# A change to a kernel

A Trainium2 kernel in raw Bass. Each change is traced through the code before it is run; then its result is given, and at the end why.

## The inputs

From the reference program:

~~~python
kernel_name = 'mk_conv_preact_d2_conv_nhwc192_r2_d35baf'
~~~

The reference program's inputs, by name, type and shape:

~~~text
x: float32 [2, 128, 128, 96]
L0_conv_w_qkv: float32 [1, 1, 96, 288]
L0_conv_b_qkv: float32 [288]
L0_conv_w_dw: float32 [3, 3, 1, 288]
L0_conv_b_dw: float32 [288]
L0_conv_temperature: float32 [1, 4, 1, 1]
L0_conv_w_out: float32 [1, 1, 96, 96]
L0_conv_b_out: float32 [96]
~~~

## The kernel

This version passes the check below. Parts that the changes do not touch are left out, as marked.

~~~python
from contextlib import ExitStack
import concourse.bass as bass
from concourse import mybir
ALU = mybir.AluOpType
ACT = mybir.ActivationFunctionType
X = mybir.AxisListType.X
F32 = mybir.dt.float32
F16 = mybir.dt.float16
BF16 = mybir.dt.bfloat16
I32 = mybir.dt.int32
U32 = mybir.dt.uint32
P = 128
B, H, W, C = 2, 128, 128, 96
HEADS = 4
HC = C // HEADS
CV = C + 1
# ... lines 17 to 19 left out
WSCALE = 1024.0
PLANE = W * C
MG = 16
MC = 8
KK = 9
MR = MC * KK
# ... lines 26 to 29 left out
PADW = W + 2
XCR = C + 6
QROWS = 32
NQ = H // QROWS
CK = 3 * MC
CW = 5 * CK
HH = C // 2
SLOTS = 12
SLOT = 8 * PADW
WV = C + 64
MSCALE = 64.0
V_TERMS = ((0, 2, ALU.subtract), (1, 2, ALU.add), (2, 1, ALU.subtract), (3, 1, ALU.subtract))
SLAB = 16
# ... lines 43 to 48 left out
        self.eng, self.sem, self.n = eng, sem, 0
# ... lines 50 to 53 left out
    def then_wait(self, ins):
        self.eng.wait_ge(self.sem, self.done(ins))
def chunk_stats(nc, img, row, stats, q, groups):
    for g in groups:
        last = nc.vector.bn_stats(stats[:, g, bass.ds(q, 1), :].rearrange("p a s -> p (a s)"),
                                  img[:, bass.ds(row, QROWS), GC * g:GC * g + GC])
# ... lines 60 to 107 left out
        last = nc.tensor.matmul(ps_col[0:C, j:j + 1], mom_c[0:1, j, :], k["ident"][0:1, 0:1], start=True, stop=True)
# ... lines 109 to 120 left out
def prepare(nc, k, ins, x, img, att_sems):
    BLOCK = 4 * C
    with ExitStack() as ctx:
        sb = lambda n, s, d: ctx.enter_context(nc.sbuf_tensor(n, s, d))
        psum = lambda n: ctx.enter_context(nc.psum_tensor(n, [P, 512], F32))
        sem = lambda n: ctx.enter_context(nc.semaphore(n))
# ... lines 127 to 148 left out
        ps_w = [psum(f"ps_w{j}_") for j in range(6)]
        weights_in = sem("weights_in")
# ... lines 151 to 162 left out
        def _(sp):
# ... lines 164 to 182 left out
        def _(pool):
# ... lines 184 to 201 left out
                nc.gpsimd.tensor_tensor(k["taps_v"][:, 3 * i:3 * i + 3], tap_sum[:, 2], tap(1)[:, 2], op
                                        ).then_inc(zeroed, 1)
# ... lines 204 to 206 left out
            nc.gpsimd.tensor_tensor(v_bias[:, :], k["taps_v"][:, :], k["w_v"][:, C:CV].to_broadcast([C, 12]), ALU.mult
                                    ).then_inc(zeroed, 1)
            pool.wait_ge(zeroed, DIAG + 1)
            for i, op in ((1, ALU.add), (2, ALU.subtract)):
                at = 3 * i + 1
# ... lines 212 to 216 left out
                last = nc.gpsimd.tensor_copy(k["wv_c"][:, 0, :, first:first + 3], v_const)
# ... lines 218 to 220 left out
                nc.gpsimd.tensor_tensor(k["wv_c"][:, 1, :, first:first + 3], v_const,
                                        k["wv_c"][:, 0, :, first:first + 3], ALU.subtract)
# ... lines 223 to 229 left out
            for j in range(6):
                h, g = divmod(j, 3)
                at = (slice(None), slice(4 * g, 4 * g + 4), slice(C * h, C * h + C))
# ... lines 233 to 259 left out
        def _(dve):
# ... lines 261 to 265 left out
            channel_moments(nc, dve, c, k, part, mom, mom_c, sums, ps_col, att_sems)
        @block.scalar
        def _(act):
            act.dma_start(w_aug[0:C, :], ins["w_qkv"].rearrange("a b c o -> (a b c) o")).then_inc(weights_in, 16)
            act.dma_start(w_aug[C:CV, :], ins["b_qkv"].rearrange("(a o) -> a o", a=1)).then_inc(weights_in, 16)
            act.dma_start(dw[0:KK, :], ins["w_dw"].rearrange("a b c o -> (a b c) o")).then_inc(weights_in, 16)
            act.dma_start(dw[KK:KK + 1, :], ins["b_dw"].rearrange("(a o) -> a o", a=1)).then_inc(weights_in, 16)
            act.dma_start(b_row[:, :], ins["b_dw"].rearrange("(a o) -> a o", a=1)).then_inc(weights_in, 16)
            act.wait_ge(weights_in, 16 * 5)
            nc.scalar.activation(of_half(w_qk[:, :]), by_half(w_aug[:, 0:2 * C]), ACT.Copy)
            nc.scalar.activation(of_half(dw_qk[:, :]), by_half(dw[:, 0:2 * C]), ACT.Copy).then_inc(made, 1)
            for i in range(2):
                nc.scalar.activation(of_half(b_mid[:, i, :]), by_half(b_row[:, 0:2 * C]), ACT.Copy,
                                     scale=(0.5 - i) * WSCALE)
# ... lines 280 to 285 left out
            nc.scalar.activation(w_t[:].rearrange("p h c -> p (h c)"), ps_t[0:C, 0:2 * CV], ACT.Copy).then_inc(made, 1)
            act.wait_ge(made, 2)
            act.wait_ge(zeroed, COMBINED)
            for t in range(12):
                last = nc.scalar.activation(diag_w[:, 0, t, :], k["ident"][0:C, 0:C], ACT.Identity,
                                            scale=taps[:, 0, t:t + 1])
                if t % 4 == 3:
                    last.then_inc(diag_a, 1)
            for j in range(6):
                h, g = divmod(j, 3)
                at = (slice(None), slice(4 * g, 4 * g + 4), slice(C * h, C * h + C))
# ... lines 297 to 299 left out
                nc.scalar.activation(w_32[at], product, ACT.Copy).then_inc(rounded, 1)
            act.wait_ge(split, 6)
            stack_rest(act, wqk_hi, wqk_lo, k["wc"], stacked_c)
            group_stats_root(nc, act, k, sums, mom, att_sems["stat_summed"], att_sems["stat_rooted"])
        @block.tensor
        def _(pe):
# ... lines 306 to 308 left out
            for h in range(3):
                of = w_aug[:, 2 * C:3 * C] if h == 2 else w_qk[:, C * h:C * h + C]
                nc.tensor.transpose(ps_t[0:C, CV * h:CV * h + CV], of, rows(CV))
            for h in range(3):
                of = dw[:, 2 * C:3 * C] if h == 2 else dw_qk[:, C * h:C * h + C]
# ... lines 314 to 316 left out
            for j in range(6):
# ... lines 318 to 325 left out
                if g == 1:
                    for i in range(2):
                        last = nc.tensor.matmul(ps_w[j][0:CV, 3 * C * i:3 * C * i + C], last_c[:, :],
# ... lines 329 to 331 left out
            channel_moments_sums(nc, pe, k, part, mom_c, sums, ps_col, att_sems)
ATT_SEMS = ("stat_ready", "stat_summed", "stat_rooted", "a_dve", "padded", "ones_in", "turned", "normed", "v0_made",
# ... lines 334 to 342 stand in the diff
    AHEAD = 3
    RELOADS = 3
    AGAIN = list(range(16, UNITS - SLOTS)) + list(range(16))
    ORDER = list(range(24, UNITS)) + list(range(UNITS - SLOTS, 24)) + AGAIN
    CHUNKS = (3, 2, 0, 1)
    STRETCHES = ((0, 8), (8, 14), (14, 22), (22, UNITS))
    slot_out = [ORDER[n % SLOTS] % SLOTS for n in range(UNITS)]
    C2 = 2 * C
# ... lines 351 to 357 stand in the diff
        vt = sb("vt", [C, 2, 8, W], F32)
        low = sb("low", [C, 3, 8, PADW], F16)
# ... lines 360 to 364 left out
        qk = sb("qk", [P, 4, 2, 2 * C2], F16)
# ... lines 366 to 368 left out
        inv = sb("inv", [C, 3, 2], F32)
        sc = sb("sc", [HH, 2, HH], F32)
# ... lines 371 to 376 stand in the diff
        wfc = sb("wfc", [XCR, 4, C], F16)
        ps = [psum(f"ps_a{j}_", [P, 2, 512]) for j in range(2)]
        ps_g = psum("ps_g", [P, 512])
        ps_f = psum("ps_s", [P, 512])
        ps_s = ps_f[:, 0:2 * GN].rearrange("p (a g) -> p a g", g=GN)
        ps_w = psum("ps_w", [P, 2, 512])
# ... lines 383 to 389 stand in the diff
        saved = [sems[f"saved{j}"] for j in range(3)]
        spreads = [len(range(j, UNITS, 3)) for j in range(3)]
        in_slot = lambda t, s: t[:, s].rearrange("p i x -> p (i x)")
        flat = lambda t, u: in_slot(t, u % SLOTS)
        dram = lambda t, u: t[:, SLOT * u:SLOT * u + SLOT]
# ... lines 395 to 400 stand in the diff
        taps_of = lambda bank: bank[:, 0:3 * C].rearrange("p (t o) -> p t o", o=C)
        tail_of = lambda bank: bank[:, 3 * C:4 * C]
        PARTS = ((3, 32, 0, 32), (2, 32, 2, 32), (0, 32, 4, 32), (1, 16, 6, 16), (1, 16, 8, 16))
        rows_of = lambda u: slice(0 if u == 0 else 4 * u + 1, min(4 * u + 5, H))
        block = ctx.enter_context(nc.Block())
        @block.sync
        def _(sp):
            def load_stretch(j):
# ... lines 409 to 413 left out
                sp.dma_start(img[:, rows, :], x[b][:, rows, :]).then_inc(rows_ready[j % 2], 16)
            def spread(u):
                sp.wait_ge(lo_done, u + 1)
                lo = lambda c, d: low[32 * c:32 * c + 32, u % 3].rearrange("p i x -> p (i x)")[:, d:SLOT]
                done = parts_in[u % 3]
                sp.dma_start(flat(xa, u)[C:P], lo(0, 0)).then_inc(done, 16)
                sp.dma_start(flat(xb, u)[C:P], lo(1, 0)).then_inc(done, 16)
                for dx in range(3):
                    sp.dma_start(flat(xc, u)[32 * dx:32 * dx + 32, 0:SLOT - dx], lo(2, dx)).then_inc(done, 16)
# ... lines 423 to 427 left out
            def reload(m):
                u, slot, done = AGAIN[m], slot_out[m], parts_in[(UNITS + m) % 3]
                sp.wait_ge(outs, 2 * m + 2)
# ... lines 431 to 433 left out
            sp.dma_start(xc[C:XCR].rearrange("p s i x -> p s (i x)"),
                         k["ones_v"][:, :].unsqueeze(1).to_broadcast([6, SLOTS, SLOT])).then_inc(ones_in, 16)
# ... lines 436 to 448 left out
            def store(j):
# ... lines 450 to 452 left out
                sp.dma_start(x1_rows[:, QROWS * C * q:QROWS * C * (q + 1)],
                             img[:, rows, :].rearrange("p a c -> p (a c)")).then_inc(x1_out, 16)
# ... lines 455 to 462 left out
        def _(pool):
# ... lines 464 to 469 left out
            def v_terms(u, which):
                at, out = 4 * (u % 4), vt[:, u % 2].rearrange("p (j i) x -> p i j x", i=4)
# ... lines 472 to 506 left out
        def _(dve):
# ... lines 508 to 522 left out
            def rows_out(n):
                s = n % 2
                dve.wait_ge(s_made, n + 1)
                nc.vector.tensor_tensor(td[:, s, 1], side[:, s, 0], side[:, s, 1], ALU.subtract).then_inc(d_made, 1)
# ... lines 527 to 540 left out
            def constants(u):
# ... lines 542 to 568 left out
                elif u == 8:
                    nc.vector.tensor_scalar(k["first_part"][:, :], k["second_block"][:, :], -1.0, 1.0 / MC, ALU.mult,
                                            ALU.add)
                    nc.vector.tensor_scalar(k["iota_less"][:, :], k["iota"][:, 0:KK], -float(MC), None, ALU.add)
                    nc.vector.tensor_scalar(k["own_big"][:], k["own"][:, :].unsqueeze(1).to_broadcast([MR, MG, MC]),
                                            BIG, None, ALU.mult)
                elif u == 9:
                    for i in range(SLABS):
# ... lines 577 to 594 stand in the diff
                low_part(u)
            for u in range(UNITS):
                if b == 0:
                    constants(u)
                rows_out(2 * u)
                qk_low(2 * u)
                rows_out(2 * u + 1)
# ... lines 602 to 609 stand in the diff
            both = lambda t: t[0:C, 0, 0:C2].rearrange("p (h o) -> p h o", h=2)
            c.then_wait(nc.vector.tensor_tensor(g_sum[:], gram[:, :, 0:C], gram[:, :, C:C2], ALU.add))
            c.then_wait(nc.vector.tensor_tensor(g_sum[:], both(ps[0]), g_sum[:], ALU.add))
            c.then_wait(nc.vector.tensor_tensor(diag[:], g_sum[:], k["ident"][0:C, 0:C].unsqueeze(1)
                                                .to_broadcast([C, 2, C]), ALU.mult))
# ... lines 615 to 620 left out
            c.then_wait(nc.vector.tensor_tensor(g_sum[:], g_sum[:], inv[:, 2, :].unsqueeze(2).to_broadcast([C, 2, C]),
# ... lines 622 to 634 left out
            for h in range(2):
                of = slice(HH * h, HH * h + HH)
# ... lines 637 to 640 left out
            nc.vector.scalar_tensor_tensor(mix[:, 1, :], ps[0][0:C, 1, 0:C], MSCALE, mix[:, 0, :], ALU.mult,
                                           ALU.subtract).then_inc(mix_lo, 1)
            for r, i in enumerate(LINES):
                taps = slice(3 * i, 3 * i + 3)
                dve.wait_ge(att_act, 3 + 3 * r + 1)
                nc.vector.scalar_tensor_tensor(wfb[0:C, taps, :], taps_of(wide[i])[0:C], 1.0 / MSCALE,
                                               wfa[0:C, taps, :], ALU.mult, ALU.subtract).then_inc(wf_split, 1)
                dve.wait_ge(att_act, 3 + 3 * r + 3)
                c.then_wait(nc.vector.tensor_scalar(wfc[C:XCR, i, :], wfc[C:XCR, i, :], k["minus_low"][C:XCR, 0:1],
                                                    None, ALU.mult))
                nc.vector.scalar_tensor_tensor(wfc[C:XCR, i, :], tail_of(rest[i])[C:XCR], 1.0 / MSCALE,
                                               wfc[C:XCR, i, :], ALU.mult, ALU.add).then_inc(wf_split, 1)
            def outer_rows(n):
                dve.wait_ge(outs, 2 * n + 2)
# ... lines 655 to 657 left out
            def inner_rows(n):
                if n < UNITS - 1:
                    dve.wait_ge(o_t, n + 1)
                else:
# ... lines 662 to 664 left out
                    c.then_wait(nc.vector.tensor_tensor(td[:, n % 2, :, C:C2], m(0), m(1), ALU.subtract))
# ... lines 666 to 675 left out
            def part_sums(j, parts=1):
                e, rows = PARTS[j][2:]
                of, slots = slice(e, e + 2 * parts), k["stats"][:, :, j:j + parts, :]
# ... lines 679 to 730 left out
        def _(act):
            def high(u):
# ... lines 733 to 736 left out
                if u >= SLOTS:
                    act.wait_ge(conv_done, 4 * (u - SLOTS) + 4)
                    act.wait_ge(saved[(u - SLOTS) // 8], 16 * 3 * min(8, UNITS - SLOTS - (u - SLOTS) // 8 * 8))
                nc.scalar.activation(xa[0:C, u % SLOTS, :, 1:W + 1], vt[:, u % 2], ACT.Identity, scale=mom_t[:, 1:2]
                                     ).then_inc(hi_done, 1)
            def duplicate(u):
                act.wait_ge(hi_done, u + 1)
                act.dma_start(flat(xb, u)[0:C], flat(xa, u)[0:C]).then_inc(dup_in[u % 3], 16)
# ... lines 745 to 747 left out
            def norm(u):
# ... lines 749 to 751 left out
                s, at = u % 2, 4 * (u % 4) + 2
# ... lines 753 to 755 left out
                centred(slice(at, at + n), ps_w[0:C, s, 0:n * W]).then_inc(normed, 1)
            def inner(n):
# ... lines 758 to 761 left out
                nc.scalar.activation(side[:, n % 2], ps[n % 2][:, 1, 0:2 * C2].rearrange("p (r o) -> p r o", r=2),
                                     ACT.Copy).then_inc(s_made, 1)
            def qk_high(n):
                act.wait_ge(y_made, n + 1)
# ... lines 766 to 779 stand in the diff
            for u in range(3):
                norm(u)
            act.wait_ge(padded, 2)
# ... lines 783 to 787 left out
            for u in range(UNITS):
# ... lines 789 to 792 left out
                if u + AHEAD < UNITS:
                    duplicate(u + AHEAD)
                inner(2 * u + 1)
# ... lines 796 to 803 stand in the diff
            act.wait_ge(att, 1)
            nc.scalar.activation(inv[:, 1, :], inv[:, 0, :], ACT.Sqrt).then_inc(att_act, 1)
# ... lines 806 to 811 left out
            nc.scalar.activation(mix[:, 0, :], ps[0][0:C, 1, 0:C], ACT.Copy, scale=MSCALE).then_inc(att_act, 1)
            for r, i in enumerate(LINES):
                taps = slice(3 * i, 3 * i + 3)
                act.wait_ge(att_pe, 4 + r)
                nc.scalar.activation(wfa[:, taps, :], taps_of(wide[i]), ACT.Copy, scale=1.0 / MSCALE).then_inc(att_act, 1)
# ... lines 817 to 820 left out
            for n in range(UNITS):
                act.wait_ge(outs, 2 * n + 1)
# ... lines 823 to 827 left out
        def _(pe):
# ... lines 829 to 842 left out
            def conv(out, u, slot, j, lines, wa, wb, wc, ready=None):
                for i in lines:
                    mm = lambda a, w, first, end: nc.tensor.matmul(out(i), a, w, start=first, stop=end)
                    edge = (u == 0 and j == 0 and i == 0) or (u == UNITS - 1 and j == 1 and i == 3)
                    if ready is not None:
                        ready(i)
                    for dx in range(3):
                        mm(xa[:, slot, 4 * j + i, dx:dx + W], wa[:, 3 * i + dx, :], dx == 0, False)
                        mm(xb[:, slot, 4 * j + i, dx:dx + W], wb[:, 3 * i + dx, :], False, False)
                    last = mm(xc[:, slot, 4 * j + i, 0:W], wc[:, i, :], False, not edge)
                    if edge:
                        last = mm(k["edge"][:, :], wc[:, i, :], False, True)
                return last
            PLACE = ((0, 0), (1, 0), (1, 1), (0, 1))
            INNER, OUTER = (1, 2), (0, 3)
            def add_zeros(bank, n):
                for _ in range(n):
                    nc.tensor.matmul(bank[:, 0:2 * C2], k["zeros"][:, 0:P], k["zeros"][:, 0:2 * C2], start=True, stop=True)
            def conv_qk(n):
                bank = ps[n % 2]
                out = lambda i: bank[:, PLACE[i][0], C2 * PLACE[i][1]:C2 * PLACE[i][1] + C2]
                for lines, free in ((INNER, s_made), (OUTER, y_made)):
                    if n >= 2:
                        pe.wait_ge(free, n - 1)
                    conv(out, n // 2, n // 2 % SLOTS, n % 2, lines, k["wa"], k["wb"], k["wc"]).then_inc(conv_done, 1)
# ... lines 868 to 876 left out
            nc.tensor.transpose(ps_w[0:C, 1, 0:W], img[:, 0, :], k["ident"][:, :]).then_inc(turned, 1)
# ... lines 878 to 901 left out
            add_zeros(ps_w[:, 1, :], 4)
            pe.wait_ge(gram_out, 1)
# ... lines 904 to 910 stand in the diff
            last.then_inc(att_pe, 1)
            add_zeros(ps_w[:, 1, :], 13)
# ... lines 913 to 918 left out
            pe.wait_ge(mix_lo, 1)
            def fold(i):
                terms = ((0, 0), (0, 1), (1, 0))
                for dx in range(3):
                    for bank, first in ((wide[i], 0), (rest[i], 32)):
                        for w_, m_ in terms:
                            nc.tensor.matmul(bank[:, C * dx:C * dx + C], k["wv_u"][:, w_, 3 * i + dx, first:first + P],
                                             mix[:, m_, :], start=(w_ == 0 and m_ == 0), stop=(w_ == 1))
                centre = i in (1, 2)
                if centre:
                    for m_ in range(2):
                        nc.tensor.matmul(tail_of(rest[i])[0:XCR], k["last_row"][:, i - 1, :], k["b_split"][:, m_, :],
                                         start=(m_ == 0), stop=False)
                for w_, m_ in terms:
                    last = nc.tensor.matmul(tail_of(rest[i])[0:XCR], k["wv_c"][:, w_, i, :], mix[:, m_, :],
                                            start=(not centre and w_ == 0 and m_ == 0), stop=(w_ == 1))
                last.then_inc(att_pe, 1)
            def at(n, j):
                return lambda i: ps[n % 2][:, PLACE[i][0], C2 * j + C * PLACE[i][1]:C2 * j + C * PLACE[i][1] + C]
            def weights_in(i):
# ... lines 939 to 952 stand in the diff
                for lines, free in ((INNER, o_s), (OUTER, o_a)):
                    if n >= 2:
                        pe.wait_ge(free, n - 1)
                    for j in range(2):
                        last = conv(at(n, j), ORDER[n], slot_out[n], j, lines, wfa, wfb, wfc)
                    last.then_inc(outs, 1)
                if n == 17:
                    pe.wait_ge(pivot_in, 1)
                    nc.tensor.matmul(ps_s[:, 0, :], k["mean_ones"][:, :], part[:, :], start=True, stop=True
                                     ).then_inc(pivot_out, 1)
# ... lines 963 to 969 stand in the diff
    PIECES = C // PIECE
    HALF = PIECE // 2
    UNITS = C // 2
    PER_PIECE = PIECE // 2
    PER_CHUNK = CHUNK // 2
# ... lines 975 to 977 left out
    TCOLS = MG * COLS * CK
    LAG = 2
# ... lines 980 to 986 stand in the diff
            std = sb("std", [P, GN], F32)
            own_w = sb("own_w", [P, 3, C], F32)
            gain = sb("gain", [P, 3, C], F32)
            mean_c = sb("mean_c", [P, C], F32)
            x_sum = sb("x_sum", [P, 2, 16, C], F32)
        part = sb("m_part", [P, 4, GN], F32)
# ... lines 993 to 999 stand in the diff
        mn = sb("mn", [MR, MG], F32)
# ... lines 1001 to 1007 stand in the diff
        (ready, summed, rooted, own, set_up, normed, hi_done, lo_done, turn_hi, turn_lo, out_hi, out_lo, chunk_done,
         f_out, gram_out, post_pe, post_act, picks, picks_spread, pick_pe, gram_out2, next_in,
         next_stats, lo_first, sum_done, *sum_out) = (sems[n] for n in GRAM_SEMS)
        SUM_ROWS, SUM_PART = 8, 16
# ... lines 1012 to 1015 left out
        piece = lambda j: img[:, :, PIECE * j:PIECE * j + PIECE]
# ... lines 1017 to 1021 left out
        def places(u):
            q = min(u // PER_CHUNK, C // CHUNK - 1)
            at = [(q, 2 * u - CHUNK * q)]
# ... lines 1025 to 1027 left out
        def _(sp):
            if b + 1 < B:
                for s_ in att_sems.values():
                    sp.sem_clear(s_)
            def load_next(q):
                if x_after is not None:
                    if q > 0:
                        sp.wait_ge(next_stats, q)
                    sp.dma_start(x_next[:], x_after[:, QROWS * q:QROWS * q + QROWS, :]).then_inc(next_in, 16)
# ... lines 1037 to 1039 left out
            for q in range(NQ):
                rows = slice(QROWS * q, QROWS * q + QROWS)
                sp.dma_start(f_dram[:, QROWS * C * q:QROWS * C * (q + 1)],
                             img[:, rows, :].rearrange("p a c -> p (a c)")).then_inc(f_out, 16)
            if b > 0:
                for q in range(H // SUM_PART):
                    sp.wait_ge(sum_done, (q + 1) * (SUM_PART // SUM_ROWS))
                    sp.dma_start(x1_rows[:, SUM_PART * C * q:SUM_PART * C * (q + 1)],
                                 x_sum[:, q % 2].rearrange("p a c -> p (a c)")).then_inc(sum_out[q % 2], 16)
# ... lines 1049 to 1054 stand in the diff
                for r in range(3):
                    for cols, n in ((slice(2, C - 2), 3.0), (slice(0, C, C - 1), 1.0), (slice(1, C - 1, C - 3), 2.0)):
                        nc.gpsimd.memset(own_w[:, r, cols], (r + 1) * n).then_inc(set_up, 1)
            for s in range(2):
                nc.gpsimd.memset(split[s][:, :, W:XP, :].rearrange("p h x c -> p h (x c)"), 0.0).then_inc(set_up, 1)
                nc.gpsimd.memset(turned_hi[s][0:HM, TCOLS:TCOLS + MC], 0.0).then_inc(set_up, 1)
            for j in range(1, PIECES):
                pool.wait_ge(hi_done, j + 2)
                nc.gpsimd.tensor_tensor(half(j, 1), piece(j), half(j, 0), ALU.subtract).then_inc(lo_done, 1)
        @block.scalar
        def _(act):
            act.wait_ge(ready, 2)
            nc.scalar.activation(mom[:, 1, :], part[:, 1, :], ACT.Sqrt, bias=k["eps"][:, 0:1]).then_inc(rooted, 1)
            def high_first(h):
                act.wait_ge(normed, h + 1)
                cols = slice(HALF * h, HALF * h + HALF)
                nc.scalar.activation(split[0][:, 0, 0:W, cols], img[:, :, cols], ACT.Copy).then_inc(hi_done, 1)
            def high(j):
# ... lines 1073 to 1075 left out
                nc.scalar.activation(half(j, 0), piece(j), ACT.Copy).then_inc(hi_done, 1)
            def out(u):
                act.wait_ge(turn_hi, u + 1)
                for q, col in places(u):
                    if q >= 2:
                        act.wait_ge(chunk_done, q - 1)
# ... lines 1082 to 1090 left out
            for j in (0, 2):
                act.wait_ge(chunk_done, C // CHUNK + j // 2)
# ... lines 1093 to 1095 left out
            for j in range(3):
                n = min(PER, MG - PER * j)
                act.wait_ge(post_pe, j + 1)
                nc.scalar.activation(g_turn[:, PER * j:PER * j + n, :],
                                     ps_t[j][0:MR, 0:n * MR].rearrange("p (g r) -> p g r", r=MR),
                                     ACT.Copy).then_inc(post_act, 1)
        @block.tensor
        def _(pe):
            pe.wait_ge(ready, 1)
# ... lines 1105 to 1114 left out
            def turn(u):
# ... lines 1116 to 1123 left out
                for h, ps, out_, done in ((0, ps_hi, out_hi, turn_hi), (1, ps_lo, out_lo, turn_lo)):
                    if u >= 2:
                        pe.wait_ge(out_, u - 1)
                    for j in range(6):
                        c_, ki = 2 * u + j // 3, j % 3
# ... lines 1129 to 1135 left out
            def gram(m, groups=range(MG)):
                q = min(m // 8, 3)
                s, at = q % 2, 3 * m - CHUNK * q
# ... lines 1139 to 1203 left out
        def _(dve):
# ... lines 1205 to 1243 left out
            def next_share(u):
                q, at = divmod(u, PER_CHUNK)
# ... lines 1246 to 1259 left out
            def sum_rows(t):
                q, at = t * SUM_ROWS // SUM_PART, t * SUM_ROWS % SUM_PART
# ... lines 1262 to 1278 left out
            if b == 0:
                dve.wait_ge(x1_out, 16 * NQ)
# ... lines 1281 to 1294 left out
            for j in (1, 3):
                dve.wait_ge(chunk_done, C // CHUNK + j // 2)
# ... lines 1297 to 1316 left out
            c.then_wait(nc.vector.tensor_tensor(d2[:], d2[:], mn[:, :].unsqueeze(2).to_broadcast([MR, MG, MC]),
# ... lines 1318 to 1322 left out
            c.then_wait(nc.vector.tensor_copy(nnt, ps_a[1][0:MG, 0:MR]))
# ... lines 1324 to 1332 left out
            c.then_wait(nc.vector.tensor_tensor(t1, u, jj_less, ALU.subtract))
            c.then_wait(nc.vector.tensor_scalar(ge, t1, 0.0, None, ALU.is_ge))
            c.then_wait(nc.vector.tensor_scalar(t1, t1, float(KK), None, ALU.add))
            c.then_wait(nc.vector.scalar_tensor_tensor(ku, ge, -float(KK), t1, ALU.mult, ALU.add))
# ... lines 1337 to 1343 left out
            c.then_wait(nc.vector.tensor_tensor(
                both[:], ps_s[:, 0:3 * KK].rearrange("p (v j) -> p v j", j=KK)
# ... lines 1346 to 1352 stand in the diff
    OUTS = 2
    NR = R + 2
# ... lines 1355 to 1357 left out
    with ExitStack() as ctx:
        sb = lambda n, s, d: ctx.enter_context(nc.sbuf_tensor(f"{n}{b}", s, d))
        sem = lambda n: ctx.enter_context(nc.semaphore(f"{n}{b}"))
        if room is not None:
            near = room[:, 0:SLOTS * NR, :].rearrange("p (s r) c -> p s (r c)", s=SLOTS)
            done_rows = room[:, SLOTS * NR:SLOTS * NR + OUTS * R, :].rearrange("p (s r) c -> p s (r c)", s=OUTS)
        else:
# ... lines 1365 to 1371 stand in the diff
        over = sb("over", [P, 2, R, WM], BF16)
        offset = sb("offset", [P, 2], F32)
        if b + 1 < B:
# ... lines 1375 to 1377 left out
        scale = sb("scale", [P, KK], F32)
        index = sb("index", [P, 2, 2, N], I32)
        acc = [ctx.enter_context(nc.psum_tensor(f"acc{s}_{b}", [P, R // BR, 512], F32)) for s in range(2)]
# ... lines 1381 to 1385 left out
        near_in, near2_in, fc_in = ([sem(f"{n}{j}_") for j in range(SLOTS)] for n in ("near_in", "near2_in", "fc_in"))
        stored = [sem(f"stored{j}_") for j in range(OUTS)]
        moved = [sem(f"moved{s}_") for s in range(2)]
# ... lines 1389 to 1392 left out
        after = {i: number[(i, KK - 1)] + 1 for i in range(N)}
        landings = lambda i: 16 * sum(1 if j < 2 else 2 for j in range(i % SLOTS, i + 1, SLOTS))
        last_row = lambda i: min(R * i + R - 1, HM - 1)
        def product_made(eng, n):
            eng.wait_ge(prod_p if on_pool[n] else prod_v, sum(p == on_pool[n] for p in on_pool[:n + 1]))
        def product_inputs(eng, n):
            i, sh = steps[n]
# ... lines 1400 to 1406 stand in the diff
            if n >= PRODS:
                eng.wait_ge(over_done, n - PRODS + 1)
        def product(vec, n):
            i, sh = steps[n]
            s, (dy, dx) = i % SLOTS, TAPS[sh]
            fv = fc[:, s, :].rearrange("p (r c) -> p r c", c=C)[:, :, dx:dx + WM]
            nv = near[:, s, :].rearrange("p (r c) -> p r c", c=C)[:, 2 - dy:2 - dy + R, 0:WM]
            return vec.tensor_tensor(prod[:, n % PRODS], fv, nv, ALU.mult)
        def run(i):
            a = (first_row(i) - (R * i - 2)) * C
            return slice(a, a + (last_row(i) - first_row(i)) * C + WM)
        def part_run(i, h):
            a, mid = run(i).start, run(i).start + HALF * C
            return slice(a, mid) if h == 0 else slice(mid, run(i).stop)
        out_p = out[b].rearrange("y x c -> y (x c)")
        block = ctx.enter_context(nc.Block())
        @block.sync
        def _(sp):
            def load_rows(dst, src, i, sem_):
                sp.dma_start(dst[:, i % SLOTS, :], src[:, R * i * C:(R * i + R) * C]).then_inc(sem_[i % SLOTS], 16)
# ... lines 1427 to 1434 stand in the diff
                        sp.wait_ge(near2_in[i % SLOTS], landings(i))
                    product_made(sp, n - 2)
                    sp.dma_start(near[MC - sh:P:MC, i % SLOTS, run(i)], near2[MC - sh:P:MC, i % SLOTS, run(i)]
                                 ).then_inc(moved[i % 2], 16)
                if sh == 5 and i + 2 < N:
                    if i >= 2:
                        product_made(sp, number[(i - 2, KK - 1)])
                        product_made(sp, number[(i - 2, KK - 2)])
                    load_rows(fc, f_dram, i + 2, fc_in)
                if sh == 4 and i == N - 2 and room is not None:
                    product_made(sp, number[(N - 3, KK - 1)])
                    rows = slice(0, AHEAD_ROWS)
                    sp.dma_start(room[:, rows, :], x[b + 1][:, rows, :]).then_inc(att_sems["rows_ready0"], 16)
                if sh == 7 and i in LAST:
                    sp.wait_ge(stored[i % OUTS], 16 * (i // OUTS))
                    sp.dma_start(done_rows[:, i % OUTS, :], out_p[:, R * i * C:(R * i + R) * C]).then_inc(last_rows, 16)
# ... lines 1451 to 1460 left out
        def _(pool):
# ... lines 1462 to 1477 left out
            for n, (i, sh) in enumerate(steps):
                if sh in (1, 3, 5, 7) and i + 2 < N:
                    product_made(pool, n)
                    if sh == 1 and i + 2 == N - 1:
                        nc.gpsimd.memset(near[:, (i + 2) % SLOTS, R * C:NR * C], 0.0).then_inc(edged, 1)
# ... lines 1483 to 1490 left out
        def _(dve):
# ... lines 1492 to 1500 left out
            c.then_wait(nc.vector.tensor_scalar(scale[:, :], k["second_block"][:, :], pick[:, 1, 2:3], None,
# ... lines 1502 to 1530 left out
        def _(act):
# ... lines 1532 to 1538 left out
            if b + 1 < B:
                group_stats_root(nc, act, k, next_sums, mom, att_sems["stat_summed"], att_sems["stat_rooted"])
            for n, (i, sh) in enumerate(steps):
# ... lines 1542 to 1544 left out
                nc.scalar.activation(rnd_m[:, n % 2], prod[:, n % PRODS], ACT.Identity,
                                     bias=k["plus_round"][:, 0:1], scale=scale[:, sh:sh + 1]).then_inc(rm_done, 1)
# ... lines 1547 to 1554 left out
        def _(pe):
            for n, (i, sh) in enumerate(steps):
                dx = TAPS[sh][1]
                bank = acc[i % 2]
                if sh == 0:
                    if i == 0 and b + 1 < B:
                        channel_moments_sums(nc, pe, k, part, mom_c, next_sums, next_col, att_sems)
                    if i == 1 and b + 1 < B:
                        pe.wait_ge(att_sems["mom_col"], 2)
# ... lines 1564 to 1578 left out
def build(nc, x, w_qkv, b_qkv, w_dw, b_dw, temperature, w_out, b_out, out):
    f_dram = [nc.dram_tensor(f"f_planes{b}", (H, PLANE), F32).ap() for b in range(B)]
    v_dram = [[nc.dram_tensor(f"v_{n}{b}", (r, (H // 4 - SLOTS) * SLOT), F16).ap() for n, r in (("a", P), ("b", P), ("c", C))]
              for b in range(B)]
    x1_rows = [out[b].rearrange("y x c -> y (x c)") for b in range(B)]
    ins = dict(w_qkv=w_qkv, b_qkv=b_qkv, w_dw=w_dw, b_dw=b_dw, temperature=temperature, w_out=w_out, b_out=b_out)
    with ExitStack() as ctx:
        sb = lambda n, s, d: ctx.enter_context(nc.sbuf_tensor(n, s, d))
        k = dict(
# ... lines 1588 to 1598 left out
            wa=sb("wa", [P, 12, 2 * C], F16), wb=sb("wb", [P, 12, 2 * C], F16), wc=sb("wc", [XCR, 4, 2 * C], F16),
            ones_v=sb("ones_v", [6, SLOT], F16), edge=sb("edge", [XCR, W], F16),
            stats=sb("stats", [P, GN, NQ + 1, 6], F32), dev=sb("dev", [P, GN, 2 * NQ], F32),
            wv_u=sb("wv_u", [C, 2, 12, WV], F16), wv_c=sb("wv_c", [C, 2, 4, XCR], F16),
            last_row=sb("last_row", [1, 2, XCR], F16), b_split=sb("b_split", [1, 2, C], F16), minus_low=sb("minus_low", [P, 1], F32),
            mom_t=sb("mom_t", [C, 2], F32), plane_i=sb("plane_i", [P, 1], I32), iota_i=sb("iota_i", [P, 32], I32),
            w_v=sb("w_v", [C, CV], F32), taps_v=sb("taps_v", [C, 12], F32),
            pivot=sb("pivot", [P, GN], F32), sums=sb("sums", [P, 2, 2, GN], F32),
        )
# ... lines 1608 to 1623 stand in the diff
    import numpy as np
    import concourse.bacc as bacc
# ... lines 1626 to 1637 left out
~~~

## The check

Each version is built for the chip and then run in the instruction-level simulator with its race detector on. The run must end, and the outputs must be finite and agree with the reference within bounds. A version can fail by a data race, a semaphore race, a deadlock, NaN or inf, wrong values, a read of memory that it has not written, or a refusal by the build. The simulator fills memory that was never written with NaN and refuses most reads of bytes that still belong to an earlier tile.

## Change 1, to the kernel above

~~~diff
--- before.py
+++ after.py
@@ -334,9 +334,9 @@
             "v_made", "hi_done", "lo_done", "mom_row", "mom_col", "conv_done", "s_made", "t_made", "d_made", "y_made",
             "qk_hi", "qk_lo", "gram_done", "gram_out", "att", "att_pe", "att_act", "wf_split", "pivot_in", "pivot_out",
             "outs", "o_s", "o_t", "o_a", "evac") \
-    + ("laid", "mix_lo") + ("rows_ready0", "rows_ready1", "parts_in0", "parts_in1", "parts_in2", "saved0", "saved1", "saved2",
+    + ("laid", "mix_lo", "v_product") + ("rows_ready0", "rows_ready1", "parts_in0", "parts_in1", "parts_in2", "saved0", "saved1", "saved2",
        "dup_in0", "dup_in1", "dup_in2")
-def attention(nc, b, k, x, img, v_dram, x1_rows, x1_out, sems):
+def attention(nc, b, k, x, img, shared, v_dram, x1_rows, x1_out, sems):
     UNITS = H // 4
     PAIRS = H // 2
     MOVES = 5
@@ -351,7 +351,7 @@
     with ExitStack() as ctx:
         sb = lambda n, s, d: ctx.enter_context(nc.sbuf_tensor(f"{n}{b}", s, d))
         psum = lambda n, s: ctx.enter_context(nc.psum_tensor(f"{n}{b}", s, F32))
-        xa = sb("xa", [P, SLOTS, 8, PADW], F16)
+        xa = shared[:, 0:SLOTS * SLOT].rearrange("p (s i x) -> p s i x", s=SLOTS, i=8)
         xb = sb("xb", [P, SLOTS, 8, PADW], F16)
         xc = sb("xc", [XCR, SLOTS, 8, PADW], F16)
         z = sb("z", [C, 18, W], F32)
@@ -371,6 +371,7 @@
         small = sb("small", [HH, 5, 2], F32)
         probs = sb("probs", [HH, 2, C], F32)
         mix = sb("mix", [C, 2, C], F16)
+        v_w = sb("v_w", [C, 3, C], F32)
         dev_w = (y[:].rearrange("p s r o -> p (s r o)")[:, 0:20 * GN]
                  .rearrange("p (a g e) -> p a g e", a=2, g=GN))
         wfa, wfb = sb("wfa", [P, 12, C], F16), sb("wfb", [P, 12, C], F16)
@@ -383,7 +384,7 @@
         (stat_ready, stat_summed, stat_rooted, dve_own, padded, ones_in, turned, normed, v0_made, v_made, hi_done,
          lo_done, mom_row, mom_col, conv_done, s_made, t_made, d_made, y_made, qk_hi, qk_lo, gram_done, gram_out, att,
          att_pe, att_act, wf_split, pivot_in, pivot_out, outs, o_s, o_t, o_a, evac) = (sems[n] for n in ATT_SEMS[:34])
-        laid, mix_lo = sems["laid"], sems["mix_lo"]
+        laid, mix_lo, v_product = sems["laid"], sems["mix_lo"], sems["v_product"]
         rows_ready = [sems[f"rows_ready{j}"] for j in range(2)]
         parts_in = [sems[f"parts_in{j}"] for j in range(3)]
         dup_in = [sems[f"dup_in{j}"] for j in range(3)]
@@ -395,6 +396,12 @@
         def reloads_seen(m):
             r = (UNITS + m) % 3
             return 16 * MOVES * spreads[r] + 16 * RELOADS * (len(range(r, UNITS + m, 3)) - spreads[r])
+        LAY_FROM = 22
+        def laid_parts(i):
+            u_ = [k["wv_u"][:, s, 3 * i:3 * i + 3, :] for s in range(2)]
+            c_ = [k["wv_c"][:, s, i, 0:C].rearrange("p (d c) -> p d c", d=3) for s in range(2)]
+            return (([t[:, :, 0:C] for t in u_], v_w[:]), ([t[:, :, C:WV] for t in u_], v_w[:, :, 0:WV - C]),
+                    (c_, v_w[:, :, WV - C:C]))
         LINES = (1, 2, 0, 3)
         wide = (ps[1][:, 0, :], ps[1][:, 1, :], ps_w[:, 0, :], ps_w[:, 1, :])
         rest = (ps[0][:, 0, :], ps[0][:, 1, :], ps_g[:, :], ps_f[:, :])
@@ -577,18 +584,17 @@
                         last = nc.vector.tensor_scalar(k["row_base"][:, i:i + 1], k["group_base"][:, :],
                                                        float(first_row(i) * C), None, ALU.add)
                     c.then_wait(last)
-            def lay_low(t):
-                i, d = divmod(t, 3)
-                by = k["taps_v"][:, t:t + 1]
-                dve.wait_ge(laid, t + 1)
-                if t == 0:
+            def lay_product(i):
+                nc.vector.tensor_tensor(v_w[:], k["w_v"][:, 0:C].unsqueeze(1).to_broadcast([C, 3, C]),
+                                        k["taps_v"][:, 3 * i:3 * i + 3].unsqueeze(2).to_broadcast([C, 3, C]), ALU.mult
+                                        ).then_inc(v_product, 1)
+            def lay_low(i):
+                dve.wait_ge(laid, i + 1)
+                if i == 0:
                     nc.vector.scalar_tensor_tensor(k["b_split"][:, 1, :], k["b_out"][:, :], MSCALE,
                                                    k["b_split"][:, 0, :], ALU.mult, ALU.subtract)
-                hi, lo = k["wv_u"][:, 0, t], k["wv_u"][:, 1, t]
-                for to, of, less in ((lo[:, 0:C], slice(0, C), hi[:, 0:C]), (lo[:, C:WV], slice(0, WV - C), hi[:, C:WV]),
-                                     (k["wv_c"][:, 1, i, 32 * d:32 * d + 32], slice(64, C),
-                                      k["wv_c"][:, 0, i, 32 * d:32 * d + 32])):
-                    nc.vector.scalar_tensor_tensor(to, k["w_v"][:, of], by, less, ALU.mult, ALU.subtract)
+                for to, of in laid_parts(i):
+                    nc.vector.tensor_tensor(to[1], of, to[0], ALU.subtract)
             first_terms()
             dve.wait_ge(padded, 2)
             for u in range(AHEAD):
@@ -602,8 +608,10 @@
                 if u + AHEAD < UNITS:
                     low_part(u + AHEAD)
                 qk_low(2 * u + 1)
-                if b == 0 and 10 <= u < 22:
-                    lay_low(u - 10)
+                if b == 0 and LAY_FROM < u <= LAY_FROM + 8 and u % 2 == 0:
+                    lay_low((u - LAY_FROM) // 2 - 1)
+                if b == 0 and LAY_FROM <= u < LAY_FROM + 8 and u % 2 == 0:
+                    lay_product((u - LAY_FROM) // 2)
             dve.wait_ge(gram_out, 1)
             dve.wait_ge(att_pe, 1)
             half = lambda t, h: t[0:C, 0, C * h:C * h + C]
@@ -766,14 +774,12 @@
                 if n >= 4:
                     act.wait_ge(gram_done, n - 3)
                 nc.scalar.activation(qk[:, n % 4, :, 0:C2], y[:, n % 2], ACT.Copy).then_inc(qk_hi, 1)
-            def lay_out(t):
-                i, d = divmod(t, 3)
-                by = k["taps_v"][:, t:t + 1]
-                if t == 0:
+            def lay_out(i):
+                if i == 0:
                     nc.scalar.activation(k["b_split"][:, 0, :], k["b_out"][:, :], ACT.Copy, scale=MSCALE)
-                for to, of in ((k["wv_u"][:, 0, t, 0:C], slice(0, C)), (k["wv_u"][:, 0, t, C:WV], slice(0, WV - C)),
-                               (k["wv_c"][:, 0, i, 32 * d:32 * d + 32], slice(64, C))):
-                    last = nc.scalar.activation(to, k["w_v"][:, of], ACT.Identity, scale=by)
+                act.wait_ge(v_product, i + 1)
+                for to, of in laid_parts(i):
+                    last = nc.scalar.activation(to[0], of, ACT.Copy)
                 last.then_inc(laid, 1)
             act.wait_ge(turned, 1)
             centred(slice(1, 2), ps_w[0:C, 1, 0:W]).then_inc(normed, 1)
@@ -796,8 +802,8 @@
                 if u + AHEAD + 2 < UNITS:
                     norm(u + AHEAD + 2)
                 qk_high(2 * u + 1)
-                if b == 0 and 4 <= u < 16:
-                    lay_out(u - 4)
+                if b == 0 and LAY_FROM < u <= LAY_FROM + 8 and u % 2 == 1:
+                    lay_out((u - LAY_FROM) // 2)
             act.wait_ge(gram_done, PAIRS + 1)
             nc.scalar.activation(gram[:], ps_g[0:C, 0:2 * C2].rearrange("p (h o) -> p h o", h=2), ACT.Copy
                                  ).then_inc(gram_out, 1)
@@ -904,7 +910,7 @@
             for h in range(2):
                 last = nc.tensor.transpose(ps[0][0:C, 0, C * h:C * h + C], gram[:, h, C:C2], k["ident"][0:C, 0:C])
             last.then_inc(att_pe, 1)
-            add_zeros(ps_w[:, 1, :], 15)
+            add_zeros(ps_w[:, 1, :], 12)
             pe.wait_ge(att, 2)
             for h in range(2):
                 last = nc.tensor.transpose(ps[1][0:C, 0, C * h:C * h + C], g_sum[:, h, :], k["ident"][0:C, 0:C])
@@ -939,14 +945,20 @@
                 r = LINES.index(i)
                 pe.wait_ge(att_act, 3 + 3 * (r + 1))
                 pe.wait_ge(wf_split, 2 * (r + 1))
-            for lines in (INNER, OUTER):
-                for i in LINES[0:2] if lines == INNER else LINES[2:4]:
-                    fold(i)
+            def unit(n, lines, ready=None):
                 for j in range(2):
-                    last = conv(at(0, j), ORDER[0], slot_out[0], j, lines, wfa, wfb, wfc,
-                                ready=weights_in if j == 0 else None)
-                last.then_inc(outs, 1)
-            for n in range(1, UNITS):
+                    last = conv(at(n, j), ORDER[n], slot_out[n], j, lines, wfa, wfb, wfc,
+                                ready=ready if j == 0 else None)
+                return last
+            fold(1)
+            fold(2)
+            unit(0, INNER, weights_in).then_inc(outs, 1)
+            fold(0)
+            fold(3)
+            unit(1, INNER)
+            unit(0, OUTER, weights_in).then_inc(outs, 2)
+            unit(1, OUTER).then_inc(outs, 1)
+            for n in range(2, UNITS):
                 if n >= SLOTS:
                     m = n - SLOTS
                     pe.wait_ge(parts_in[(UNITS + m) % 3], reloads_seen(m) + 16 * RELOADS)
@@ -963,7 +975,7 @@
 GRAM_SEMS = ("m_ready", "m_summed", "m_rooted", "m_dve", "m_set_up", "m_normed", "m_hi", "m_lo", "turned_h", "turned_l",
              "out_h", "out_l", "chunk_done", "f_out", "grams_out", "post_pe", "post_act", "picks", "picks_spread",
              "pick_pe", "grams_out2", "next_in", "next_stats", "lo_first", "sum_done", "sum_out0", "sum_out1")
-def motif_grams(nc, b, k, img, x_after, f_dram, x1_rows, x1_out, att_sems, sems):
+def motif_grams(nc, b, k, img, shared, fc_ahead, x_after, f_dram, x1_rows, x1_out, att_sems, sems):
     CHUNK = 24
     COLS = CHUNK + 2
     PIECE = 12
@@ -980,7 +992,7 @@
     with ExitStack() as ctx:
         sb = lambda n, s, d: ctx.enter_context(nc.sbuf_tensor(f"{n}{b}", s, d))
         split = [sb(f"split{s}_", [P, 2, XP, PIECE], F16) for s in range(2)]
-        turned_hi = [sb(f"turned_hi{s}_", [P, TCOLS + 8], F16) for s in range(2)]
+        turned_hi = [shared[:, 0:TCOLS + 8], sb("turned_hi1_", [P, TCOLS + 8], F16)]
         turned_lo = [sb(f"turned_lo{s}_", [P, TCOLS + 8], F16) for s in range(2)]
         x_next = sb("x_next", [P, QROWS, C], F32) if x_after is not None else None
         if b > 0:
@@ -993,7 +1005,9 @@
         mom = sb("m_mom", [P, 2, GN], F32)
         g_half = sb("g_half", [CW, MG, CW], F32)
         g_turn = sb("g_turn", [MR, MG, MR], F32)
-        g_all = sb("g_all", [MR, MG, MR], F32)
+        after_turned = (TCOLS + 8) // 2
+        g_all = (shared[:].bitcast(F32)[0:MR, after_turned:after_turned + MG * MR]
+                 .rearrange("p (g r) -> p g r", g=MG))
         blk = sb("blk", [MR, MG, MC], F32)
         tmp = sb("tmp", [MR, MG, MC], F32)
         d2 = sb("d2", [MR, MG, MC], F32)
@@ -1001,7 +1015,9 @@
         nnt, eq2 = (g_half[0:MG, j, 0:MR] for j in range(2))
         sel = g_half[0:MG, 2, 0:6 * KK].rearrange("p (v j) -> p v j", j=KK)
         block_picks = sb("block_picks", [MG, 3, KK], F32)
-        both = sb("both", [P, 2, 3, KK], F32)
+        after_all = after_turned + MG * MR
+        both = (shared[:].bitcast(F32)[:, after_all:after_all + 6 * KK]
+                .rearrange("p (h v j) -> p h v j", h=2, v=3))
         bank = [ctx.enter_context(nc.psum_tensor(f"ps_m{j}_{b}", [P, 512], F32)) for j in range(8)]
         acc, ps_hi, ps_lo = bank[0:4], bank[4:6], bank[6:8]
         ps_s, ps_t, ps_a = bank[7], bank[4:7], bank[0:2]
@@ -1049,6 +1065,10 @@
                 for done in sum_out:
                     sp.wait_ge(done, 16 * (H // SUM_PART // 2))
             sp.wait_ge(f_out, 16 * NQ)
+            sp.wait_ge(chunk_done, 3)
+            fc = shared[:].bitcast(F32)[:, 0:2 * SLAB * C].rearrange("p (s e) -> p s e", s=2)
+            for i in range(2):
+                sp.dma_start(fc[:, i, :], f_dram[:, SLAB * i * C:SLAB * (i + 1) * C]).then_inc(fc_ahead, 16)
         @block.gpsimd
         def _(pool):
             if b > 0:
@@ -1346,7 +1366,7 @@
                 .unsqueeze(1).to_broadcast([P, 2, 3, KK]),
                 k["own_block"][:].unsqueeze(2).to_broadcast([P, 2, 3, KK]), ALU.mult))
             c.then_wait(nc.vector.tensor_reduce(k["pick"][:], both[:], X, ALU.add))
-def motif_terms(nc, b, k, x, room, f_dram, out, gram_sems, att_sems):
+def motif_terms(nc, b, k, x, room, shared, fc_ahead, f_dram, out, gram_sems, att_sems):
     R = SLAB
     N = SLABS
     SLOTS = 4
@@ -1365,7 +1385,7 @@
             near = sb("near", [P, SLOTS, NR * C], F32)
             done_rows = sb("done_rows", [P, OUTS, R * C], F32)
         near2 = sb("near2", [P, SLOTS, NR * C], F32)
-        fc = sb("fc", [P, SLOTS, R * C], F32)
+        fc = shared[:].bitcast(F32)[:, 0:SLOTS * R * C].rearrange("p (s e) -> p s e", s=SLOTS)
         prod = sb("prod", [P, PRODS, R, WM], F32)
         rnd_m = sb("rnd_m", [P, 2, R, WM], F32)
         rnd = sb("rnd", [P, RNDS, R, WM], F32)
@@ -1400,7 +1420,10 @@
             s = i % SLOTS
             if sh == 0:
                 eng.wait_ge(near_in[s], landings(i))
-                eng.wait_ge(fc_in[s], 16 * (i // SLOTS + 1))
+                if i < 2:
+                    eng.wait_ge(fc_ahead, 32 * (b + 1))
+                else:
+                    eng.wait_ge(fc_in[s], 16 * ((i - 2) // SLOTS + 1))
                 eng.wait_ge(edged, 2 if i == N - 1 else 1)
             else:
                 eng.wait_ge(moved[i % 2], 16 * (8 * (i // 2) + sh))
@@ -1427,8 +1450,6 @@
             if b + 1 < B:
                 for s_ in gram_sems.values():
                     sp.sem_clear(s_)
-            for i in range(2):
-                load_rows(fc, f_dram, i, fc_in)
             for n, (i, sh) in enumerate(steps):
                 if sh >= 1:
                     if sh == 1:
@@ -1608,16 +1629,18 @@
         x1_out = ctx.enter_context(nc.semaphore("x1_out"))
         gram_sems = {n: ctx.enter_context(nc.semaphore(n)) for n in GRAM_SEMS}
         att_sems = {n: ctx.enter_context(nc.semaphore(n)) for n in ATT_SEMS}
+        fc_ahead = ctx.enter_context(nc.semaphore("fc_ahead"))
+        shared = sb("shared", [P, SLOTS * SLOT], F16)
         held = ExitStack()
         img = held.enter_context(nc.sbuf_tensor("img0", [P, H, C], F32))
         prepare(nc, k, ins, x, img, att_sems)
         for b in range(B):
-            attention(nc, b, k, x, img, v_dram[b], x1_rows[b], x1_out, att_sems)
-            motif_grams(nc, b, k, img, x[b + 1] if b + 1 < B else None, f_dram[b], x1_rows[b], x1_out, att_sems,
+            attention(nc, b, k, x, img, shared, v_dram[b], x1_rows[b], x1_out, att_sems)
+            motif_grams(nc, b, k, img, shared, fc_ahead, x[b + 1] if b + 1 < B else None, f_dram[b], x1_rows[b], x1_out, att_sems,
                         gram_sems)
             held.close()
             img = held.enter_context(nc.sbuf_tensor(f"img{b + 1}", [P, H, C], F32)) if b + 1 < B else None
-            motif_terms(nc, b, k, x, img, f_dram[b], out, gram_sems, att_sems)
+            motif_terms(nc, b, k, x, img, shared, fc_ahead, f_dram[b], out, gram_sems, att_sems)
 _INS = ["x", "L0_conv_w_qkv", "L0_conv_b_qkv", "L0_conv_w_dw", "L0_conv_b_dw", "L0_conv_temperature",
         "L0_conv_w_out", "L0_conv_b_out"]
 def kernel(**inputs):
~~~

### Trace

1. The diff, hunk by hunk.
- `ATT_SEMS` gains `v_product`; `attention` takes `shared`.
- `xa` becomes a view of `shared`; `v_w` [96, 3, 96] F32 is new.
- `LAY_FROM = 22` and `laid_parts` are new.
- DVE `lay_product(i)`/`lay_low(i)` and ACT `lay_out(i)` replace the twelve per-tap steps; `laid` now counts to 4.
- `add_zeros` goes from 15 to 12.
- PE: units 0 and 1 are interleaved with the folds, with an `outs` increment of 2.
- `motif_grams`: `turned_hi[0]`, `g_all` and `both` are views of `shared`; SP preloads fc slots 0 and 1 on `fc_ahead`.
- `motif_terms`: `fc` is a view of `shared`; slabs 0 and 1 wait on `fc_ahead`, the others on a new `fc_in` count; the two initial loads go.
- `build`: `fc_ahead` and `shared` [128, 12480] F16 are allocated before `img0`.

2. Do the views fit? `SLOT` = 8*130 = 1040, so `shared` holds 12*1040 = 12480 halves = 6240 floats. `xa` uses all of it. `TCOLS` = 16*26*24 = 9984, so `turned_hi[0]` takes 9992 halves = floats 0..4996. `g_all` takes 16*72 = 1152 floats, 4996..6148. `both` takes 54, 6148..6202. `fc` takes 4*1536 = 6144. All lie below 6240, and the F32 views start at whole words.

3. Do live views overlap? In `motif_grams` the three views are disjoint. The preload writes floats 0..3072, all inside `turned_hi[0]`, so its safety hangs on `sp.wait_ge(chunk_done, 3)`.

4. What does `chunk_done` 3 mean? ACT's `out` waits `chunk_done, q - 1` before chunk q overwrites buffer q%2: q=2 waits 1 (chunk 0 consumed), q=3 waits 2 (chunk 1). Hence 3 means chunk 2 is consumed. The later waits are 4 and 5, for chunk 3's group halves. `gram` reads s = q%2 with q capped at 3, so chunk 3 reads buffer 1. In `places`, u≥36 gives q=3, and a possible overlap goes back to q=2, which chunk 2's gram itself needs. The increments are PE's, and the Trainium skill's TensorE page says matmuls complete in program order. The increment lines themselves are left out; the printed waits fix the meaning.

5. Is the preload's DRAM source complete? `sp.wait_ge(f_out, 16 * NQ)` stands just before it: all four stores have landed. The two DMAs are last on SP, so no later SP work is held up.

6. Can slabs 0 and 1 be read too early? The waits are 32 for b=0 and 64 for b=1. `fc_ahead` is in neither cleared dictionary, and each image adds 32. Both DMAs share it, but only the full total is awaited, so the DMA page's warning about partial counts does not bite. Sh>0 steps are reached through the `moved` wait, whose DMA follows `product_made(sp, n - 2)`.

7. `fc_in` counts: i=2 and 3 wait 16 (first use of slots 2, 3); i=4 and 5 wait 16*((2 or 3)//4+1) = 16 (now the first loads on slots 0, 1); i=6 and 7 wait 32 (second use of slots 2, 3). SP loads exactly i+2 at sh==5. Load 4 waits for (0,8) and (0,7), which orders it behind the preload. The counts match.

8. Slot 3 of `fc` (floats 4608..6144) crosses the old `g_all`. It is loaded in the `motif_terms` block, after the block holding every `g_all` access. `both` is last read by a reduce under `c.then_wait`. For b=1, `xa` starts on stale bytes, but it was a fresh buffer per call before, so its padding already had to be made in each call behind `padded`; those lines are left out.

9. Leftover `xa` DMAs into the gram phase? Stores to `v_dram` are awaited through `saved` before slots are reused, reloads through `parts_in` before PE reads, duplicates before the convs. The memset of `turned_hi[0]` is in a later block.

10. Lay schedule. DVE: product(0..3) at u=22, 24, 26, 28; low(0..3) at u=24, 26, 28, 30. ACT: out(0..3) at u=23, 25, 27, 29. All are below 32. At u=24 DVE does low(0), then product(1).

11. Hazards on `v_w`. Product(i) to ACT: `v_product, i + 1`. Product(i) to DVE's own low(i): v_product, then ACT, then `dve.wait_ge(laid, i + 1)`, a real semaphore path. ACT reads against product(i+1): the same `laid` wait, and ACT is FIFO. DVE's low(i) reads followed by product(i+1)'s write are a same-engine write after read; the VectorE page describes stale reads after writes, while here the earlier instruction streams its input before the later one starts behind its drain.

12. Deadlock? DVE at u=24 needs ACT's end of u=23, that is `qk_high(47)`, which needs `y_made` 48 from DVE's u=23 `rows_out(47)`. ACT at u=23 needs DVE's product(0) from u=22. No cycle.

13. Shapes: `u_` is [96,3,160]; the parts 0:96 and 96:160 pair with `v_w` 0:96 and 0:64. `c_` is [96,3,32], paired with 64:96. Same columns as before. The product is rounded to fp32 before the low half, an error far below fp16 splitting. `b_split` high is written before `laid` 1, and the low part after it. PE folds wait on `mix_lo`, later on DVE than every low.

14. PE interleave. `unit(0, INNER)` writes `ps[0][:,1]` = `rest[1]`; `weights_in(1)` waits `att_act` 6 and `wf_split` 2, past both reads. `unit(1, INNER)` writes `ps[1][:,1]` = `wide[1]`: also read before those counts. It needs only weight lines 1 and 2, awaited already. Is `wide[0]` hit? It is `ps[1][:,0]`, a different bank, so ACT and DVE may read it meanwhile.

15. `unit(0, OUTER)` writes `ps[0][:,0]` = `rest[0]` after `att_act` 12 and `wf_split` 6. `unit(1, OUTER)` writes `wide[0]`, also released by those. No other bank is touched.

16. `outs` goes 1, 3, 4. ACT n=0 needs 1; DVE n=0 needs 2, met at 3; ACT n=1 needs 3, with inner 1 finished earlier in PE order; n=1 outer needs 4. Reload m=0 needs 2, met when unit 0 is finished; m=1 needs 4. From n=2 on, counts are unchanged. Does an increment of 2 on a matmul build? The skill's overview says compute semaphores increment by 1, stated as a constraint; whether an immediate of 2 is refused is not otherwise shown. This remains a residual risk.

17. Space. Grams: +24960 against 19984+4608+216 = 24808, so +152 bytes. Terms: +384. Attention: +1152. Prepare: +24960 with only `img0` and small weights beside it. Full totals cannot be formed. Two more semaphores are added.

18. Weighing. No ordering or count fault was found. The riskiest access is the preload over `turned_hi[0]`, closed by `sp.wait_ge(chunk_done, 3)`. Next are the increment of 2 and the small growth in space. The forecast is a pass.

Verdict before the run: it passes the check (chance of passing: 84 in 100).

### Result

The version failed with a data race.

~~~text
RaceCondition: Single-core race (core 0)
WRITE(v_w0) without proper synchronization with prior op READ(v_w0) which is DVE instruction #361, but this WRITE is only synchronized with DVE instructions through #357.
Prior Instruction I-2037 : DVE TensorTensor out=[dt.float16@wv_u_set+1920:[[3840, 96], [160, 3], [1, 96]]] in=[dt.float32@v_w0_set:[[288, 96], [1, 288]], dt.float16@wv_u_set:[[3840, 96], [160, 3], [1, 96]]] op=AluOpType.subtract 
Current Instruction I-2040 : DVE TensorTensor out=[dt.float32@v_w0_set:[[288, 96], [1, 288]]] in=[dt.float32@w_v_set:[[97, 96], [0, 3], [1, 96]], dt.float32@taps_v_set+3:[[12, 96], [1, 3], [0, 96]]] op=AluOpType.mult  update:S[v_product]++1
~~~

## Trying a fix

The prior READ is I-2037, DVE instruction #361: the first subtract of `lay_low(0)`, since offset 1920 = 12*160 is the low half of `wv_u` for taps 0 to 2. The WRITE is I-2040, the multiply of `lay_product(1)` (`taps_v_set+3`); its ordering reaches only DVE #357. At u=24 the loop calls both back to back. The `laid` wait orders the product behind ACT's reads, but nothing orders it behind DVE's own. Step 11 named this pair and wrongly trusted queue order; the single `v_w` set it off. A repair can make DVE wait for the subtracts' completion. The last subtract of `lay_low` is the place, covering all three reads, and products 2 and 3 too, through `c`, as `constants` already does.

~~~diff
--- before.py
+++ after.py
@@ -595,5 +595,6 @@
                                                    k["b_split"][:, 0, :], ALU.mult, ALU.subtract)
                 for to, of in laid_parts(i):
-                    nc.vector.tensor_tensor(to[1], of, to[0], ALU.subtract)
+                    last = nc.vector.tensor_tensor(to[1], of, to[0], ALU.subtract)
+                c.then_wait(last)
             first_terms()
             dve.wait_ge(padded, 2)
~~~

The wait on the last subtract puts every read of `v_w` before the next product, for all four lines. It depends on DVE alone, so it adds no cycle, and no space is taken. The four extra counts on `c` are harmless if, as is likely, only DVE waits on that semaphore. Later parts of the change, the PE interleave and the preload, may still hide a second fault; their printed waits look complete. Chance of passing: 86 in 100.

The patched version passed the check.

The run confirms that the wait on the last subtract orders each `lay_low` ahead of the next product for this check; the patched version was not run on a chip. It cures the fault and keeps the change, giving up any overlap between the last subtract and DVE's next instruction. The wait after `lay_low(3)` guards no later product. That only DVE waits on the semaphore of `c` is a guess at left-out lines.

## Why change 1 failed

The deciding rule comes from the message: for this checker, a write after a read on DVE, where as here the writing instruction does not itself read those bytes, needs a wait or an explicit drain that covers that read's completion, as the patch's wait on a later subtract does; queue order does not count. Before the change these products had no scratch tile: each `scalar_tensor_tensor` over `laid` taps took its product straight from `w_v` and `taps_v`, so no such tile was rewritten. Harm on a chip is unclear: the Trainium skill's measured stale case is a same-engine read after a write, the opposite order.

The trace in hindsight. Step 11 went wrong. It found the exact pair, "DVE's low(i) reads followed by product(i+1)'s write", and closed it with "the earlier instruction streams its input before the later one starts behind its drain". No printed line of the kernel supports that. The VectorE page calls the drain a start-to-start gap, not a visibility fence, and adds that an op which is not held starts earlier.

The printed code gave enough to leave the suspicion open. `nc.vector.tensor_tensor(to[1], of, to[0], ALU.subtract)` has no `then_inc`, and `lay_product` opens with no wait, although DVE elsewhere wraps reused scratch such as `t1` in `c.then_wait`.

Step 18's "No ordering or count fault was found" repeats the error and puts the preload first as the risk. Step 16's doubt about the `outs` increment of 2 is answered for this check by the patched version, which keeps it and passed.

To carry over. When a raw kernel adds a scratch tile that one engine reads and then rewrites in a later round, look for a wait that covers the completion of that engine's last read before the rewrite; a wait on a later compute instruction of the same in-order engine also serves. Queue order and the drain did not satisfy this checker.
